# A change to a kernel

A Trainium2 kernel in raw Bass. Each change is traced through the code before it is run; then its result is given, and at the end why.

## The inputs

From the reference program:

~~~python
kernel_name = 'mk_macaron_d2_jaxref_r8_7d0402'
~~~

The reference program's inputs, by name, type and shape:

~~~text
L0_attn_x: float32 [8, 256, 128]
L0_attn_ln_scale: float32 [128]
L0_attn_ln_bias: float32 [128]
L0_attn_W_hidden: float32 [128, 512]
L0_attn_b_hidden: float32 [512]
L0_attn_W_qk: float32 [128, 128]
L0_attn_b_qk: float32 [128]
L0_attn_os_weight: float32 [2, 128]
L0_attn_os_bias: float32 [2, 128]
L0_attn_W_out: float32 [256, 128]
L0_attn_b_out: float32 [128]
L0_ffn_norm_scale: float32 [128]
L0_ffn_w_router: float32 [8, 128]
L0_ffn_w_up: float32 [8, 512, 128]
L0_ffn_w_down: float32 [8, 128, 256]
L1_attn_wq: float32 [128, 64]
L1_attn_bq: float32 [64]
L1_attn_wk: float32 [128, 64]
L1_attn_bk: float32 [64]
L1_attn_wv: float32 [128, 128]
L1_attn_bv: float32 [128]
L1_attn_wo: float32 [128, 128]
L1_attn_bo: float32 [128]
L1_ffn_norm_scale: float32 [128]
L1_ffn_w_router: float32 [8, 128]
L1_ffn_w_up: float32 [8, 704, 128]
L1_ffn_w_down: float32 [8, 128, 352]
~~~

## The kernel

This version passes the check below. Parts that the changes do not touch are left out, as marked.

~~~python
import concourse.bass as bass
from concourse import mybir
from contextlib import ExitStack
F32 = mybir.dt.float32
F32R = mybir.dt.float32r
BF16 = mybir.dt.bfloat16
I32 = mybir.dt.int32
ALU = mybir.AluOpType
ACT = mybir.ActivationFunctionType
AX = mybir.AxisListType
P = 128
NT = 512
TB = NT // P
NB = 4
E = 8
SEQ = 256
HID = 256
HIDDEN = (256, 352)
CHUNKS = (2, 3)
PAD = 32
RING = 6
AHEAD = 4
HEADS, F, G = 16, 4, 8
LAYER = (0, 0, 1, 1)
BIAS = 2 * HID + 2 * P
HUGE = 3.0e38
GROUPS = [[0], [1], [2], [3]]
STEP = [[0, 1, 2, 3], [0, 1, 2, 3], [0, 1, 2, 3], [0, 1, 2, 3]]
NG = len(GROUPS)
GROUP_OF = [[g for b in range(NB) for g in STEP[s] if b in GROUPS[g]] for s in range(4)]
TILES = [(2 * NT * len(g) + E * (P - 1)) // P for g in GROUPS]
CH = [TB * len(g) for g in GROUPS]
PARTS = [(s, g) for s in range(4) for g in STEP[s]]
START = [{}, {}, {}, {}]
SLOTS = 0
for s_, g_ in PARTS:
    START[s_][g_] = SLOTS
    SLOTS += TILES[g_]
LAYER1 = START[2][STEP[2][0]]
PHASE = [(s, g) for s, g in PARTS for _ in range(TILES[g])]
ROUNDS = [(s, g, a, min(4, TILES[g] - a)) for s, g in PARTS for a in range(0, TILES[g], 4)]
END_ROUND = [START[s][g] + a + n for s, g, a, n in ROUNDS]
ROUND_OF = [r for r, (s, g, a, n) in enumerate(ROUNDS) for _ in range(n)]
GATHER = 3
STORE = 3
DOWN = 2
ROWS_AT = 2
LOAD_ROWS = 3
LEAD = 38
LAG = (3, 25, 9, 15, 2)
COMBINE = (((8, 10),),
# ... lines 52 to 54 left out
ATTENTION = (({3: 11, 4: 11, 5: 12, 6: 12, 7: 14, 8: 15, 9: 16, 10: 17, 11: 18, 12: 19, 13: 19, 14: 20, 15: 21},),
             None,
             ({3: 13, 4: 14, 5: 15, 6: 16, 7: 17, 8: 18, 9: 18, 10: 18, 11: 19, 12: 19, 13: 22, 14: 22, 15: 23, 16: 24, 17: 26, 18: 27, 19: 27, 20: 29, 21: 30},),
             None)
ROUTE = (({"stats": 3, "guess": 3, "root": 8, "norm": 8, "skip": 15, "z": 9, "score": 12, "first": 12, "second": 15, "rank": 17, "assign": 17, "weights": 25, "scatter": 23},
          {"stats": 8, "guess": 10, "root": 11, "norm": 16, "skip": 17, "z": 20, "score": 23, "first": 23, "second": 23, "rank": 24, "assign": 24, "weights": 27, "scatter": 30},
# ... lines 61 to 64 left out
WAY = ((1, 2, 0, 0), (0, 0, 0, 0), (0, 0, 0, 0), (0, 0, 0, 0), (0, 0, 0, 0))
SPAN = 60
FIRST_SLOT = -30
END_SLOT = SLOTS + 14
ROUND_AT = [START[s][g] + a - ROWS_AT for s, g, a, n in ROUNDS]
LOAD_AT = [t - LOAD_ROWS for t in ROUND_AT]
def end_of(s, b):
    g = GROUP_OF[max(s, 0)][b]
    late = LAG[s + 1] * GROUPS[g].index(b)
    return (START[0][g] - LEAD if s < 0 else START[s][g] + TILES[g]) + late
def chains(t):
    return [(s, b, t - end_of(s, b)) for s in range(-1, 4) for b in range(NB) if 0 <= t - end_of(s, b) < SPAN]
def t_stages(s, b, o):
    return [j for j, at in ATTENTION[s][WAY[s + 1][b]].items() if at == o]
def route_at(s1, b):
    return ROUTE[s1][WAY[s1][b]]
def combine_at(s, b):
    return COMBINE[s][WAY[s + 1][b]]
# ... lines 83 to 92 left out
UP_TURN = []
for n_, (s_, g_) in enumerate(PHASE):
    UP_TURN += [(n_, "both")] if LAYER[s_] == 0 else [(n_, "gate"), (n_, "up")]
UP_BANK = {turn: q for q, turn in enumerate(UP_TURN)}
LATE = 8
LAST = PARTS[-1]
LATE_AT = START[LAST[0]][LAST[1]] + LATE
LATE_TILES = TILES[LAST[1]] - LATE
LATE_T, LATE_STORE, LATE_LOAD = (LATE_AT - LATE + at for at in (-8, -7, -6))
LATE_MATRIX = [LATE_AT - LATE + at for at in (1, 2, 8, 11, 12, 13, 14)]
LATE_SUM = {SLOTS - 1: (0, 1), SLOTS: (2, 3), SLOTS + DOWN: tuple(range(4, LATE_TILES))}
class Links:
    def __init__(self, eng, sem):
        self.eng, self.sem, self.n = eng, sem, 0
    def __call__(self, ins):
        self.n += 1
        ins.then_inc(self.sem, 1)
        self.eng.wait_ge(self.sem, self.n)
def after(eng, sem, count):
    if count > 0:
        eng.wait_ge(sem, count)
def macaron(nc, x, up0, down0, up1, down1a, down1b, router, norm, att0_w, att0_qk, att0_out, att0_cols,
            att1_w, att1_out, bias_rows, out):
    ctx = ExitStack()
    with ctx:
        def sb(name, cols, dt=F32, rows=P):
            return ctx.enter_context(nc.sbuf_tensor(name, [rows, cols], dt))
        def sem(name):
            return ctx.enter_context(nc.semaphore(name))
        def bank(name):
            return ctx.enter_context(nc.psum_tensor(name, [P, NT], F32))
# ... lines 124 to 128 left out
        X = sb("x_res", NB * NT)
        Z = sb("rms_out", NB * NT)
# ... lines 131 to 136 left out
        R = [region[:, i * NT:(i + 1) * NT] for i in range(8)]
# ... lines 138 to 173 left out
        wsum = sb("w_sum", TB)
        w1 = [sb(f"w_first{b}", TB) for b in range(NB)]
        w2 = [sb(f"w_second{b}", TB) for b in range(NB)]
        pick = [sb(f"picked{g}", CH[g] * 2 * E) for g in range(NG)]
        chosen = [sb(f"chosen{g}", (CH[g] + 1) * E, BF16) for g in range(NG)]
        JT = max(CH)
        over_tile = sb("over_tile", E * JT)
        n_tiles = sb("n_tiles", E)
        end_tile = sb("end_tile", E)
        base = sb("base", E)
        row_of = sb("row_of", max(CH) * E)
        row_pick = sb("row_pick", max(CH) * 2 * E)
        pos_f = sb("rows_of_f", 2 * max(CH))
        rows_1 = sb("rows_from_one", 2 * TB)
        pos = [sb(f"rows_of{g}", CH[g] * 2, I32) for g in range(NG)]
        is_end = sb("is_end", max(TILES) * E)
        eid_f = sb("expert_f", max(TILES))
        eid = [sb(f"expert{g}", TILES[g], I32) for g in range(NG)]
        ident = sb("ident", P)
        ones = sb("ones", P)
# ... lines 194 to 200 left out
        prio = sb("priority", TB * E)
        tile_no = sb("tile_no", max(TILES) * E)
        tile_rows = sb("tile_rows", E * JT)
        zeros = sb("zeros", NT)
        brows = sb("bias_rows", BIAS, BF16, rows=3)
        bias_v, bias_o0, bias_qkv, bias_o1 = (brows[:, a:z] for a, z in ((0, HID), (HID, HID + P), (HID + P, 2 * HID + P), (2 * HID + P, BIAS)))
        wr = sb("router", 2 * E)
        wn = sb("norm", 2)
        w_hid = sb("a0_hidden", 2 * HID)
        w_qk = sb("a0_qk", P)
        w_o0 = sb("a0_out", 2 * P)
        cols0 = sb("a0_cols", 9)
        w_qkv = sb("a1_qkv", 2 * P)
        w_o1 = sb("a1_out", P)
        U = [bank(f"up_gate{i}") for i in range(3)]
        Y = [bank(f"y{i}") for i in range(2)]
        S = [bank(f"side{i}") for i in range(3)]
        xg_d = [nc.dram_tensor(f"rows_dram{g}", [TILES[g] * P, P], F32, kind="Internal").ap() for g in range(NG)]
        y_d = [nc.dram_tensor(f"y_dram{g}", [TILES[g] * P, P], F32, kind="Internal").ap() for g in range(NG)]
        early_d = nc.dram_tensor("y_early", [(LATE + 1) * P, P], F32, kind="Internal").ap()
        late_d = nc.dram_tensor("late_rows_dram", [4 * TB, P], F32, kind="Internal").ap()
        x_loaded = [sem(f"x_loaded{b}") for b in range(NB)]
        norm_loaded = sem("norm_loaded")
        small_loaded = sem("small_loaded")
        up_loaded = [sem(f"up_loaded{i}") for i in range(RING)]
        bias_loaded = sem("bias_loaded")
        down_loaded = sem("down_loaded")
        down1_loaded = sem("down1_loaded")
        zero_stored = [sem(f"zero_stored{g}") for g in range(NG)]
        scattered = [sem(f"scattered{g}") for g in range(NG)]
        rows_loaded = [sem(f"rows_loaded{i}") for i in range(4)]
        y_stored = [sem(f"y_stored{i}") for i in range(4)]
        gathered = [[sem(f"gathered{b}_{h}") for h in range(2)] for b in range(NB)]
        out_stored = sem("out_stored")
        late_stored, late_loaded, early_zero = sem("late_stored"), sem("late_loaded"), sem("early_zero")
        late_ready, late_T, late_copied, late_matrix, late_sum = sem("late_ready"), sem("late_T"), sem("late_copied"), sem("late_matrix"), sem("late_sum")
        zeros_ready = sem("zeros_ready")
        consts, const_base, const_pe = sem("consts"), sem("const_base"), sem("const_pe")
        bias_split = sem("bias_split")
        rows_T, rows_ready, s2_free = sem("rows_T"), sem("rows_ready"), sem("s2_free")
        gate_done, up_done = sem("gate_done"), sem("up_done")
        silu_done, mult_done = sem("silu_done"), sem("mult_done")
        down_done, y_done = sem("down_done"), sem("y_done")
        x_done, combined = [sem(f"x_done{s}") for s in range(4)], sem("combined")
        ln1_var, ln1_rstd = sem("ln1_var"), sem("ln1_rstd")
        yn_ready, ynT_ready, xT_ready = sem("yn_ready"), sem("ynT_ready"), sem("xT_ready")
        proj_ready, proj_used = sem("proj_ready"), sem("proj_used")
        qk_ready, sim_ready, relu_ready, sq_ready = sem("qk_ready"), sem("sim_ready"), sem("relu_ready"), sem("sq_ready")
        av_ready, og_ready, ao_ready = sem("av_ready"), sem("og_ready"), sem("ao_ready")
        qkv_ready, min_ready, v_ready, exp_ready = sem("qkv_ready"), sem("min_ready"), sem("v_ready"), sem("exp_ready")
        phi_ready, kv_ready, hi_ready, lo_ready, kcum_ready, den_used = sem("phi_ready"), sem("kv_ready"), sem("hi_ready"), sem("lo_ready"), sem("kcum_ready"), sem("den_used")
        cum_ready, cum_used = sem("cum_ready"), sem("cum_used")
        att_ready, attT_ready, attT_used = sem("att_ready"), sem("attT_ready"), sem("attT_used")
        b_var, b_rstd, z_ready, skip_done = sem("b_var"), sem("b_rstd"), sem("z_ready"), sem("skip_done")
        onehot_ready = sem("onehot_ready")
        zT_ready, score_ready, d_ready, th_ready = sem("zT_ready"), sem("score_ready"), sem("d_ready"), sem("th_ready")
        chosen_ready, rank_ready, pos_ready, eid_ready = sem("chosen_ready"), sem("rank_ready"), sem("pos_ready"), sem("eid_ready")
        skip_ready, dve_link = sem("skip_ready"), sem("dve_link")
        def xs(t, b, at=0, n=NT):
            return t[:, b * NT + at:b * NT + at + n]
        def tiles(ap, cols=P):
            return ap.rearrange("p (t c) -> p t c", c=cols)
        def over(ap, n):
            return ap.unsqueeze(2).to_broadcast([ap.shape[0], ap.shape[1], n])
        def last_of(s, b):
            return b == GROUPS[GROUP_OF[s][b]][-1]
        def gidx(s, g):
            return PARTS.index((s, g)) + 1
        def turns(s, g):
            return sum(g in STEP[i] for i in range(s + 1))
        block = ctx.enter_context(nc.Block())
        @block.sync
        def _(sp):
            def load_x(b):
                sp.dma_start(tiles(xs(X, b)), x[b * NT:(b + 1) * NT, :].rearrange("(t p) d -> p t d", p=P)).then_inc(x_loaded[b], 16)
            def store_zeros(g):
                view = xg_d[g].rearrange("(p t) d -> p t d", p=P)
                for a in range(0, TILES[g], 4):
                    n = min(4, TILES[g] - a)
                    sp.dma_start(view[:, a:a + n, :], tiles(zeros[:, 0:n * P])).then_inc(zero_stored[g], 16)
            load_x(0)
            sp.dma_start(wn[:, :], norm).then_inc(norm_loaded, 16)
            sp.dma_start(wr[:, :], router).then_inc(norm_loaded, 16)
            sp.wait_ge(zeros_ready, 1)
            store_zeros(0)
            load_x(1)
            sp.dma_start(dn0[:, :], down0).then_inc(down_loaded, 16)
            load_x(2)
            load_x(3)
            sp.dma_start(stage[:, :], bias_rows).then_inc(bias_loaded, 16)
            for dst, src in ((w_hid, att0_w), (w_qk, att0_qk), (w_o0, att0_out), (cols0, att0_cols), (w_qkv, att1_w), (w_o1, att1_out)):
                sp.dma_start(dst[:, :], src).then_inc(small_loaded, 16)
            store_zeros(1)
            def load_rows(r):
                if r == 0:
                    return
                s, g, a, n = ROUNDS[r]
                sp.wait_ge(scattered[g], 16 * 2 * CH[g] * turns(s, g))
                if r >= 4:
                    sp.wait_ge(s2_free, S2_TURN["rows", r - 4])
                sp.dma_start(tiles(xg[r % 4][:, 0:n * P]), xg_d[g][a * P:(a + n) * P, :].rearrange("(t p) d -> p t d", p=P)).then_inc(rows_loaded[r % 4], 16)
            def load_up(n):
                s, g = PHASE[n]
                l = LAYER[s]
                w = 2 * HIDDEN[l]
                a = n - START[s][g]
                if a == 0:
                    sp.wait_ge(eid_ready, gidx(s, g))
                if n >= RING:
                    sp.wait_ge(gate_done, n - RING + 1)
                    after(sp, up_done, n - RING + 1 - LAYER1)
                v = sp.value_load(eid[g][0:1, a:a + 1], min_val=0, max_val=E - 1)
                sp.dma_start(upW[n % RING][:, 0:w], (up0, up1)[l][:, bass.ds(v * w, w)]).then_inc(up_loaded[n % RING], 16)
            def slot(t):
                if 0 <= t + AHEAD < SLOTS:
                    load_up(t + AHEAD)
                for r in range(len(ROUNDS)):
                    s, g, a, n = ROUNDS[r]
                    if (s, g) == LAST and a >= LATE:
                        continue
                    if END_ROUND[r] + (STORE if (s, g) != LAST else 1) - 1 == t:
                        y_to = early_d if (s, g) == LAST else y_d[g]
                        sp.wait_ge(y_done, r + 1)
                        sp.dma_start(y_to[a * P:(a + n) * P, :].rearrange("(t p) d -> p t d", p=P), tiles(ysb[r % 4][:, 0:n * P])).then_inc(y_stored[r % 4], 16)
                for r in range(len(ROUNDS)):
                    if LOAD_AT[r] == t:
                        load_rows(r)
                for g in range(2, NG):
                    if t == 10 * g - 18:
                        store_zeros(g)
                if t == LATE_STORE:
                    sp.wait_ge(late_copied, 1)
                    sp.dma_start(late_d, late_rows[:, :]).then_inc(late_stored, 16)
                if t == LATE_LOAD:
                    sp.wait_ge(late_stored, 16)
                    sp.dma_start(late_all[:, :], late_d.rearrange("a p -> (a p)").unsqueeze(0).to_broadcast([P, 4 * NT])).then_inc(late_loaded, 16)
                if t == 32:
                    sp.dma_start(dn1a[:, :], down1a).then_inc(down1_loaded, 16)
                    sp.dma_start(dn1b[:, :], down1b).then_inc(down1_loaded, 16)
                    sp.dma_start(early_d[LATE * P:, :], zeros[:, 0:P]).then_inc(early_zero, 16)
                for s, b, o in chains(t):
                    if s == 3 and o == combine_at(s, b)[1]:
                        sp.wait_ge(x_done[s], b + 1)
                        sp.dma_start(out[b * NT:(b + 1) * NT, :].rearrange("(t p) d -> p t d", p=P), tiles(xs(X, b))).then_inc(out_stored, 16)
            for t in range(FIRST_SLOT, END_SLOT):
                slot(t)
            sp.wait_ge(out_stored, 16 * NB)
        @block.gpsimd
        def _(pool):
# ... lines 350 to 359 left out
            pool.memset(ones_b[:, :], 1.0)
            pool.memset(mhalf[:, :], -0.5)
            for e in range(E):
                pool.memset(tiles(prio[:, :], E)[:, :, e:e + 1], float(E - e))
            for j in range(max(TILES)):
                pool.memset(tile_no[:, j * E:(j + 1) * E], float(j))
            for j in range(JT):
                pool.memset(tiles(tile_rows[:, :], JT)[:, :, j:j + 1], float(j * P))
            for g in range(NG):
                last = pool.memset(chosen[g][:, CH[g] * E:(CH[g] + 1) * E], 0.0)
            last.then_inc(consts, 1)
            pool.wait_ge(const_base, 5)
            pool.affine_select(out=ident[:, :], in_=ident[:, :], compare_op=ALU.not_equal, fill=1.0, base=0,
                               pattern=[[-1, P]], channel_multiplier=1).then_inc(consts, 1)
            pool.affine_select(out=row1[:, :], in_=row1[:, :], compare_op=ALU.is_gt, fill=0.0, base=0,
                               pattern=[[0, 1]], channel_multiplier=1).then_inc(consts, 1)
            pool.affine_select(out=row2[:, :], in_=row2[:, :], compare_op=ALU.is_gt, fill=0.0, base=-1,
                               pattern=[[0, 1]], channel_multiplier=1).then_inc(consts, 1)
            pool.affine_select(out=tri[:, :], in_=tri[:, :], compare_op=ALU.is_ge, fill=0.0, base=0,
                               pattern=[[1, P]], channel_multiplier=-1).then_inc(consts, 1)
            pool.affine_select(out=before_me[:, :], in_=before_me[:, :], compare_op=ALU.is_gt, fill=0.0, base=0,
                               pattern=[[1, P]], channel_multiplier=-1).then_inc(consts, 1)
            pool.wait_ge(consts, 7)
            pool.tensor_copy(before_b[:, :], before_me[:, :]).then_inc(const_pe, 1)
            def pace(t):
                if 1 < t <= SLOTS:
                    pool.wait_ge(silu_done, t - 1)
            def route(s1, b, o, t):
                k = NB * s1 + b + 1
                g = GROUP_OF[s1][b]
                if o == route_at(s1, b)["root"]:
                    pool.wait_ge(b_var, k)
                    pool.tensor_tensor(b_rs[:, :], b_ve[:, :], mhalf[:, :], ALU.pow).then_inc(b_rstd, 1)
                c = o - route_at(s1, b)["scatter"]
                if last_of(s1, b) and 0 <= c < CH[g]:
                    if c == 0:
                        pool.wait_ge(pos_ready, gidx(s1, g))
                        if turns(s1, g) == 1:
                            pool.wait_ge(zero_stored[g], 16 * ((TILES[g] + 3) // 4))
                    pace(t)
                    for at in (2 * c, 2 * c + 1):
                        pool.indirect_dma_start(out=xg_d[g], out_offset=bass.IndirectOffsetOnAxis(ap=pos[g][:, at:at + 1], axis=0),
                                                in_=xs(Z, GROUPS[g][c // TB], c % TB * P, P), in_offset=None,
                                                bounds_check=TILES[g] * P - 1, oob_is_err=False).then_inc(scattered[g], 16)
            def gather(s, b, o, t):
                g = GROUP_OF[s][b]
                c = o - GATHER
                if (s, g) == LAST:
                    return
                if 0 <= c < TB:
                    if c == 0:
                        for r in range(len(ROUNDS)):
                            if ROUNDS[r][0:2] == (s, g):
                                pool.wait_ge(y_stored[r % 4], 16 * (r // 4 + 1))
                        after(pool, combined, NB * s + b - 1)
                    pace(t)
                    i = TB * GROUPS[g].index(b) + c
                    for k2 in range(2):
                        at = 2 * i + k2
                        pool.indirect_dma_start(out=gath[b % 2][:, (TB * k2 + c) * P:(TB * k2 + c + 1) * P], out_offset=None,
                                                in_=y_d[g], in_offset=bass.IndirectOffsetOnAxis(ap=pos[g][:, at:at + 1], axis=0),
                                                bounds_check=TILES[g] * P - 1, oob_is_err=False).then_inc(gathered[b][c // 2], 16)
            def gather_early(c):
                s, g = LAST
                b = GROUPS[g][0]
                if c == 0:
                    for r in range(len(ROUNDS)):
                        if ROUNDS[r][0:2] == LAST and ROUNDS[r][2] < LATE:
                            pool.wait_ge(y_stored[r % 4], 16 * (r // 4 + 1))
                    pool.wait_ge(early_zero, 16)
                    pool.wait_ge(late_ready, 1)
                    pool.wait_ge(combined, NB * s + b - 1)
                for k2 in range(2):
                    at = 2 * c + k2
                    pool.indirect_dma_start(out=gath[b % 2][:, (TB * k2 + c) * P:(TB * k2 + c + 1) * P], out_offset=None,
                                            in_=early_d, in_offset=bass.IndirectOffsetOnAxis(ap=early_pos[:, at:at + 1], axis=0),
                                            bounds_check=(LATE + 1) * P - 1, oob_is_err=False).then_inc(gathered[b][c // 2], 16)
            def attention(l, j, ka):
                if j == 5:
                    pool.wait_ge(ln1_var, ka + 4 * l)
                    pool.tensor_tensor(a_rs[:, :], a_ve[:, :], mhalf[:, 0:TB], ALU.pow).then_inc(ln1_rstd, 1)
                if l == 1 and j in (13, 14, 15, 16):
                    t = j - 13
                    if t == 0:
                        pool.wait_ge(phi_ready, ka)
                    if t % 2 == 0:
                        pool.wait_ge(v_ready, 2 * ka - 1 + t // 2)
                    kk = R[0][:, t * P + 64:(t + 1) * P].rearrange("p (h f) -> p h f", f=F)
                    vv = R[1][:, t * P:(t + 1) * P].rearrange("p (h g) -> p h g", g=G)
                    pool.tensor_tensor(R[3 + t].rearrange("p (h f g) -> p h f g", f=F, g=G),
                                       kk.unsqueeze(3).to_broadcast([P, HEADS, F, G]),
                                       vv.unsqueeze(2).to_broadcast([P, HEADS, F, G]), ALU.mult).then_inc(kv_ready, 1)
            def slot(t):
                for s, b, o in chains(t):
                    if s in (0, 2):
                        for j in t_stages(s, b, o):
                            attention(s // 2, j, b + 1)
                    if s < 3:
                        route(s + 1, b, o, t)
                    if s >= 0:
                        gather(s, b, o, t)
                if 0 <= t - LATE_AT - GATHER < TB:
                    gather_early(t - LATE_AT - GATHER)
# ... lines 463 to 465 left out
        def _(act):
            def store_y(r):
                n = ROUNDS[r][3]
                act.wait_ge(down_done, r + 1)
                if r >= 4:
                    act.wait_ge(y_stored[r % 4], 16 * (r // 4))
                act.activation(ysb[r % 4][:, 0:n * P], Y[r % 2][:, 0:n * P], ACT.Copy).then_inc(y_done, 1)
            def silu(n):
                l = LAYER[PHASE[n][0]]
                w = CHUNKS[l] * P
                act.wait_ge(gate_done, n + 1)
                src = U[UP_BANK[n, "both" if l == 0 else "gate"] % 3][:, 0:w]
                act.activation(hid[n % 4][:, 0:w], src, ACT.Silu).then_inc(silu_done, 1)
            def rows(r):
                s, g, a, n = ROUNDS[r]
                act.wait_ge(rows_T, r + 1)
                act.activation(xgT[r % 3][:, 0:n * P], S[2][:, 0:n * P], ACT.Copy, scale=wn[:, LAYER[s]:LAYER[s] + 1]).then_inc(s2_free, 1)
            def route(s1, b, o):
                l = LAYER[s1]
                k = NB * s1 + b + 1
                if o == route_at(s1, b)["z"]:
                    act.wait_ge(zT_ready, k)
                    act.activation(zT[:, :], S[2][:, :], ACT.Copy, scale=wn[:, l:l + 1]).then_inc(s2_free, 1)
                if o == route_at(s1, b)["skip"] + 1:
                    act.wait_ge(z_ready, k)
                    act.wait_ge(skip_ready, k)
                    for c in range(TB):
                        last = act.activation(xs(X, b, c * P, P), xs(X, b, c * P, P), ACT.Identity, scale=b_mul[:, c:c + 1], bias=b_add[:, c:c + 1])
                    last.then_inc(skip_done, 1)
                if o == route_at(s1, b)["rank"]:
                    act.wait_ge(d_ready, k)
                    if l == 0:
                        act.activation(th[:, 0:TB], lg[:, 0:TB], ACT.Tanh, scale=0.5).then_inc(th_ready, 1)
                    else:
                        act.activation(th[:, :], lg[:, :], ACT.Tanh, scale=0.5).then_inc(th_ready, 1)
            def attention(l, j, ka):
                if j == 7:
                    act.wait_ge(ynT_ready, ka + 4 * l)
                    if l == 0:
                        act.activation(xT[:, :], S[1][:, :], ACT.Identity, scale=cols0[:, 0:1], bias=cols0[:, 1:2]).then_inc(xT_ready, 1)
                    else:
                        act.activation(xT[:, :], S[1][:, :], ACT.Copy).then_inc(xT_ready, 1)
                if l == 0:
                    for i in {8: (0, 1), 9: (2, 3), 10: (4,)}.get(j, ()):
                        act.wait_ge(proj_ready, 5 * ka - 4 + i)
                        dst, src, bias = ((R[0], S[0], cols0[:, 2:3]), (R[2], S[1], cols0[:, 3:4]), (R[3], S[0], cols0[:, 4:5]),
                                          (R[4], S[1], 0.0), (R[5], S[0], 0.0))[i]
                        act.activation(dst, src[:, :], ACT.Silu, bias=bias).then_inc(proj_used, 1)
                    if j in (11, 12):
                        q = j - 11
                        act.wait_ge(sim_ready, 2 * ka - 1 + q)
                        act.activation(R[6 + q], S[1 - q][:, :], ACT.Relu, scale=1.0 / SEQ).then_inc(relu_ready, 1)
                else:
                    if j in (10, 13):
                        q = (j - 10) // 3
                        if q == 0:
                            act.wait_ge(min_ready, 2 * ka - 1)
                        else:
                            act.wait_ge(phi_ready, ka)
                        act.activation(tiles(R[1][:, q * SEQ:(q + 1) * SEQ]), tiles(S[q][:, :], 2 * P)[:, :, P:2 * P], ACT.Copy).then_inc(v_ready, 1)
                    if j == 11:
                        act.wait_ge(min_ready, 2 * ka)
                        act.activation(R[2], R[2], ACT.Exp).then_inc(exp_ready, 1)
                        act.activation(spare[:, 1:2], ones[:, 0:1], ACT.Silu)
                    if j in (13, 14, 15, 16):
                        t = j - 13
                        act.wait_ge(kv_ready, 4 * ka - 3 + t)
                        act.activation(kv_hi[t][:, :], R[3 + t], ACT.Copy).then_inc(hi_ready, 1)
                    if j == 20:
                        act.wait_ge(attT_ready, ka)
                        act.activation(R[1], S[1][:, :], ACT.Copy).then_inc(attT_used, 1)
            def slot(t):
                if 0 <= t < SLOTS:
                    silu(t)
                if t == LATE_T:
# ... lines 541 to 562 left out
        def _(dve):
            link = Links(dve, dve_link)
            def mult(n):
                l = LAYER[PHASE[n][0]]
                w = CHUNKS[l] * P
                dve.wait_ge(silu_done, n + 1)
                if l == 0:
                    u = U[UP_BANK[n, "both"] % 3][:, w:2 * w]
                else:
                    dve.wait_ge(up_done, n + 1 - LAYER1)
                    u = U[UP_BANK[n, "up"] % 3][:, 0:w]
                h = hid[n % 4][:, 0:w]
                dve.tensor_tensor(h, u, h, ALU.mult).then_inc(mult_done, 1)
            def stats(b, st):
                for t in range(TB):
                    last = dve.bn_stats(st[:, 6 * t:6 * t + 6], xs(X, b, t * P, P))
                link(last)
            def variance(st, mv, ve, eps2, first):
                for t in range(TB):
                    last = dve.bn_aggr(mv[:, 2 * t:2 * t + 2], st[:, 6 * t:6 * t + 6])
                link(last)
                var = mv[:, 1:2 * TB:2]
                ins = dve.tensor_scalar(ve[:, 0:TB], var, 1e-5, None, ALU.add)
                if eps2 is not None:
                    link(ins)
                    both = ve[:, TB:2 * TB] if first else ve[:, 0:TB]
                    ins = dve.scalar_tensor_tensor(both, ve[:, 0:TB], eps2, var, ALU.mult, ALU.add)
                return ins
            def normalise(dst, b, mv, rs):
                for c in range(TB):
                    last = dve.tensor_scalar(dst[:, c * P:(c + 1) * P], xs(X, b, c * P, P), mv[:, 2 * c:2 * c + 1], rs[:, c:c + 1],
                                             ALU.subtract, ALU.mult)
                return last
            def combine(s, b, o):
                for h in range(2):
                    if o != combine_at(s, b)[h]:
                        continue
                    dve.wait_ge(gathered[b][h], 16 * TB * (s + 1))
                    if h == 0:
                        dve.wait_ge(skip_done, NB * s + b + 1)
                    for k2, wk in ((0, w1[b]), (1, w2[b])):
                        for c in (2 * h, 2 * h + 1):
                            last = dve.scalar_tensor_tensor(xs(X, b, c * P, P), gath[b % 2][:, (TB * k2 + c) * P:(TB * k2 + c + 1) * P], wk[:, c:c + 1],
                                                            xs(X, b, c * P, P), ALU.mult, ALU.add)
                        if k2 == 0:
                            link(last)
                    if h == 0:
                        link(last)
                        continue
                    last.then_inc(combined, 1)
                    dve.wait_ge(combined, NB * s + b + 1)
                    if (s, GROUP_OF[s][b]) == LAST:
                        dve.wait_ge(late_sum, 1)
                        dve.tensor_tensor(xs(X, b), xs(X, b), S[0][:, :], ALU.add).then_inc(x_done[s], 1)
                    elif s in (1, 3):
                        dve.memset(spare[:, 0:1], 0.0).then_inc(x_done[s], 1)
            def route(s1, b, o):
                l = LAYER[s1]
                k = NB * s1 + b + 1
                g = GROUP_OF[s1][b]
                c0 = TB * GROUPS[g].index(b)
                v = lambda t: tiles(t[:, :], E)
                picked = pick[g][:, :].rearrange("p (c k e) -> p c k e", k=2, e=E)
                oh1, oh2 = (picked[:, c0:c0 + TB, i, :] for i in range(2))
                at = route_at(s1, b)
                if o == at["stats"]:
                    if s1 == 0:
                        dve.wait_ge(x_loaded[b], 16)
                    else:
                        dve.wait_ge(x_done[s1 - 1], b + 1)
                    stats(b, b_st)
                if o == at["guess"]:
                    variance(b_st, b_mv, b_ve, 1e-6, True).then_inc(b_var, 1)
                mu = b_mv[:, 0:2 * TB:2]
                if o == at["norm"]:
                    dve.wait_ge(b_rstd, k)
                    normalise(xs(Z, b), b, b_mv, b_rs[:, TB:2 * TB]).then_inc(z_ready, 1)
                if o == at["skip"]:
                    after(dve, skip_done, k - 1)
                    dve.tensor_scalar(b_mul[:, :], b_rs[:, 0:TB], 0.5, 1.0, ALU.mult, ALU.add)
# ... lines 643 to 672 left out
                if o == route_at(s1, b)["weights"]:
                    weights(l, b, k)
                    if (s1, g) == LAST:
                        link(dve.tensor_reduce(late_no[:, LATE_TILES:], before_me[:, :].unsqueeze(1), AX.X, ALU.add))
                        for j in range(LATE_TILES):
                            last = dve.tensor_scalar(late_no[:, j:j + 1], late_no[:, LATE_TILES:], -1.0, float((LATE + j + 1) * P - 1), ALU.mult, ALU.add)
                        link(last)
                        dve.tensor_copy(late_cols[:, 2 * TB:3 * TB], w1[b][:, :])
                        dve.tensor_copy(late_cols[:, 3 * TB:], w2[b][:, :]).then_inc(late_ready, 1)
            def late_tile(j):
                if j == 0:
                    dve.wait_ge(late_loaded, 16)
                m = late_m[j][:, :]
                dve.scalar_tensor_tensor(m, late_all[:, 0:NT], late_no[:, j:j + 1], late_all[:, 2 * NT:3 * NT], ALU.is_equal, ALU.mult)
                after(dve, late_matrix, j)
                link(dve.scalar_tensor_tensor(late_m2[:, :], late_all[:, NT:2 * NT], late_no[:, j:j + 1], late_all[:, 3 * NT:], ALU.is_equal, ALU.mult))
                dve.tensor_tensor(m, m, late_m2[:, :], ALU.add).then_inc(late_matrix, 1)
            def assign(s1, b, o):
                g = GROUP_OF[s1][b]
                picked = pick[g][:, :].rearrange("p (c k e) -> p c k e", k=2, e=E)
                if o == route_at(s1, b)["assign"] and last_of(s1, b):
                    n = CH[g]
                    t = TILES[g]
                    dve.wait_ge(rank_ready, gidx(s1, g))
                    total = S[2][:, n * E:(n + 1) * E]
# ... lines 698 to 710 left out
                    if (s1, g) == LAST:
                        dve.tensor_scalar(early_pos[:, :], pos_f[:, 0:2 * n], float(LATE * P), None, ALU.min)
                        dve.tensor_copy(late_cols[:, 0:2 * TB].rearrange("p (k c) -> p k c", c=TB), pos_f[:, 0:2 * n].rearrange("p (c k) -> p k c", k=2))
                    ended = tiles(is_end[0:1, 0:t * E], E)
                    link(dve.tensor_tensor(ended, end_tile[0:1, :].unsqueeze(1).to_broadcast([1, t, E]), tiles(tile_no[0:1, 0:t * E], E), ALU.is_le))
                    link(dve.tensor_reduce(eid_f[0:1, 0:t], ended, AX.X, ALU.add))
                    dve.tensor_scalar(eid[g][0:1, :], eid_f[0:1, 0:t], float(E - 1), None, ALU.min).then_inc(eid_ready, 1)
                    if s1 == 0 and b == 0:
                        onehot()
            def onehot():
                link(dve.tensor_scalar(rows_1[:, :], pos_f[:, 0:2 * TB], 1.0, None, ALU.add))
                for c in range(TB):
                    last = dve.tensor_scalar(R[c], R[4], rows_1[:, 2 * c:2 * c + 1], None, ALU.is_equal)
                link(last)
                for c in range(TB):
                    last = dve.scalar_tensor_tensor(R[c], R[4], rows_1[:, 2 * c + 1:2 * c + 2], R[c], ALU.is_equal, ALU.add)
                last.then_inc(onehot_ready, 1)
            def weights(l, b, k):
# ... lines 729 to 732 left out
                else:
# ... lines 734 to 737 left out
                    link(dve.reciprocal(wsum[:, :], wsum[:, :]))
                    link(dve.tensor_scalar(w1[b][:, :], wsum[:, :], 0.5, None, ALU.mult))
                    link(dve.tensor_tensor(w2[b][:, :], w1[b][:, :], lg[:, TB * E:TB * (E + 1)], ALU.mult))
            def attention(l, s, j, b, ka):
# ... lines 742 to 747 left out
                if j == 4:
                    variance(a_st, a_mv, a_ve, 1e-5 if l == 0 else None, False).then_inc(ln1_var, 1)
                if j == 6:
                    dve.wait_ge(ln1_rstd, ka + 4 * l)
# ... lines 752 to 769 left out
                else:
                    if j in (9, 10):
                        q = j - 9
                        dve.wait_ge(qkv_ready, 2 * ka - 1 + q)
                        dve.tensor_scalar(tiles(R[2][:, q * SEQ:(q + 1) * SEQ]), tiles(S[q][:, :], 2 * P)[:, :, 0:P], 0.0, None,
                                          ALU.min).then_inc(min_ready, 1)
                    if j == 12:
# ... lines 777 to 781 left out
                    if j == 15:
# ... lines 783 to 785 left out
                        link(dve.tensor_reduce(den[:, :], kden[:, :].rearrange("p (a f) -> p a f", f=F), AX.X, ALU.add))
                        link(dve.tensor_scalar(den[:, :], den[:, :], 1e-6, None, ALU.add))
                        link(dve.reciprocal(rden[:, :], den[:, :]))
                    if j in (16, 17, 18, 19):
# ... lines 790 to 801 left out
                    if j == 21:
                        dve.wait_ge(ao_ready, NB + ka)
                        dve.tensor_tensor(xs(X, b), xs(X, b), S[0][:, :], ALU.add).then_inc(x_done[s], 1)
            def slot(t):
                if 0 <= t < SLOTS:
                    mult(t)
                for j in range(LATE_TILES):
# ... lines 809 to 831 left out
        def _(pe):
            def claim(kind, *key):
                after(pe, s2_free, S2_TURN[(kind, *key)] - 1)
            held = {}
            def down(n):
# ... lines 837 to 848 left out
                if l == 1:
                    last = pe.matmul(y, hid[n % 4][0:96, 2 * P:3 * P], dn1b[:, bass.ds(v * P, P)], start=False, stop=True)
                if n + 1 == END_ROUND[r]:
                    last.then_inc(down_done, 1)
            def bank_free(q):
                if q < 3:
                    return
                n, kind = UP_TURN[q - 3]
                if kind == "gate":
                    pe.wait_ge(silu_done, n + 1)
                else:
                    pe.wait_ge(mult_done, n + 1)
            def up(n):
# ... lines 862 to 878 left out
                if l == 0:
                    q = UP_BANK[n, "both"]
                    bank_free(q)
                    for i, at in enumerate((w, w + P, 0, P)):
                        last = pe.matmul(U[q % 3][:, i * P:(i + 1) * P], upW[n % RING][:, at:at + P], rows_, start=True, stop=True)
                    last.then_inc(gate_done, 1)
                else:
                    for kind, at, done in (("gate", w, gate_done), ("up", 0, up_done)):
                        q = UP_BANK[n, kind]
                        bank_free(q)
                        for c in range(3):
                            last = pe.matmul(U[q % 3][:, c * P:(c + 1) * P], upW[n % RING][:, at + c * P:at + (c + 1) * P], rows_, start=True, stop=True)
                        last.then_inc(done, 1)
            def rows(r):
# ... lines 893 to 905 left out
            def route(s1, b, o):
                l = LAYER[s1]
                k = NB * s1 + b + 1
                g = GROUP_OF[s1][b]
                if o == route_at(s1, b)["z"]:
                    pe.wait_ge(z_ready, k)
                    claim("z", s1, b)
                    for t in range(TB):
                        last = pe.transpose(S[2][:, t * P:(t + 1) * P], xs(Z, b, t * P, P), ident[:, :])
                    last.then_inc(zT_ready, 1)
                if o == route_at(s1, b)["score"]:
                    claim("score", s1, b)
                    for t in range(TB):
                        last = pe.matmul(S[2][:, t * E:(t + 1) * E], zT[:, t * P:(t + 1) * P], wr[:, l * E:(l + 1) * E], start=True, stop=True)
                    last.then_inc(score_ready, 1)
                if o == route_at(s1, b)["rank"] and last_of(s1, b):
                    n = CH[g]
                    pe.wait_ge(chosen_ready, k)
                    claim("rank", s1, b)
                    pe.matmul(S[2][:, 0:(n + 1) * E], before_b[:, :], chosen[g][:, :], start=True, stop=False)
                    for c in range(n):
                        col = chosen[g][:, c * E:(c + 1) * E].unsqueeze(1).to_broadcast([P, n - c, E])
                        last = pe.matmul(tiles(S[2][:, (c + 1) * E:(n + 1) * E], E), ones_b[:, :], col, start=False, stop=(c == n - 1))
                    last.then_inc(rank_ready, 1)
            def attention(l, j, ka):
# ... lines 931 to 938 left out
                if l == 0:
# ... lines 940 to 947 left out
                    if j in (9, 10):
                        q = j - 9
                        pe.wait_ge(proj_used, 5 * ka - 3 + q)
                        pe.matmul(tiles(S[1 - q][:, :], HID), ones_b[0:3, :], bias_v.unsqueeze(1).to_broadcast([3, 2, HID]), start=True, stop=False)
                        for t in range(2):
                            last = pe.matmul(S[1 - q][:, t * HID:(t + 1) * HID], xT[:, (2 * q + t) * P:(2 * q + t + 1) * P], w_hid[:, 0:HID], start=False, stop=(t == 1))
                        last.then_inc(proj_ready, 1)
                    if j in (10, 11):
# ... lines 956 to 970 left out
                    if j == 15:
                        pe.wait_ge(og_ready, 2 * ka)
                        pe.matmul(tiles(S[1][:, :]), ones_b[0:3, :], bias_o0.unsqueeze(1).to_broadcast([3, TB, P]), start=True, stop=False)
                        for t in range(TB):
                            for c in range(2):
                                last = pe.matmul(S[1][:, t * P:(t + 1) * P], R[2 + c][:, t * P:(t + 1) * P], w_o0[:, c * P:(c + 1) * P], start=False, stop=(t == TB - 1 and c == 1))
                        last.then_inc(ao_ready, 1)
                else:
                    if j in (8, 9):
                        q = j - 8
                        pe.wait_ge(xT_ready, NB + ka)
                        pe.matmul(tiles(S[q][:, :], 2 * P), ones_b[0:3, :], bias_qkv.unsqueeze(1).to_broadcast([3, 2, 2 * P]), start=True, stop=False)
                        for t in range(2):
                            last = pe.matmul(S[q][:, t * 2 * P:(t + 1) * 2 * P], xT[:, (2 * q + t) * P:(2 * q + t + 1) * P], w_qkv[:, :], start=False, stop=(t == 1))
                        last.then_inc(qkv_ready, 1)
                    if j == 14:
                        pe.wait_ge(phi_ready, ka)
                        o = S[0][:, 0:TB * 64].rearrange("p (q t c) -> p t q c", t=2, c=64)
                        k_of = R[0].rearrange("p (q t c) -> p t q c", t=2, c=P)
                        pe.matmul(tiles(S[0][:, 0:TB * 64], 64), tri[:, :], tiles(R[0])[:, :, 64:P], start=True, stop=False)
                        pe.matmul(o[:, 1], ones[:, :], k_of[:, 0, :, 64:P], start=False, stop=True).then_inc(kcum_ready, 1)
                    if j in (15, 16, 17, 18):
                        t = j - 15
# ... lines 994 to 1000 left out
                        o = S[(t + 1) % 2][:, :]
                        pe.matmul(o, tri_r[:, :], kv_hi[t][:, :], start=True, stop=False)
                        last = pe.matmul(o, tri_r[:, :], kv_lo[t][:, :], start=False, stop=(t % 2 == 0))
                        if t % 2:
                            pe.matmul(o, ones_r[:, :], kv_hi[t - 1][:, :], start=False, stop=False)
                            last = pe.matmul(o, ones_r[:, :], kv_lo[t - 1][:, :], start=False, stop=True)
                        last.then_inc(cum_ready, 1)
                    if j == 20:
# ... lines 1009 to 1012 left out
                    if j == 21:
                        pe.wait_ge(attT_used, ka)
                        pe.matmul(tiles(S[0][:, :]), ones_b[0:3, :], bias_o1.unsqueeze(1).to_broadcast([3, TB, P]), start=True, stop=False)
                        for t in range(TB):
                            last = pe.matmul(S[0][:, t * P:(t + 1) * P], R[1][:, t * P:(t + 1) * P], w_o1[:, :], start=False, stop=(t == TB - 1))
                        last.then_inc(ao_ready, 1)
            def late(j):
                r = ROUND_OF[LATE_AT + j]
                a = (LATE + j) % 4
                if j == 0:
                    pe.wait_ge(late_copied, 1)
# ... lines 1024 to 1032 left out
            def slot(t):
# ... lines 1034 to 1037 left out
                if t == LATE_T:
                    pe.wait_ge(x_done[2], NB)
                    pe.wait_ge(late_ready, 1)
                    pe.transpose(S[0][0:4 * TB, 0:P], late_cols[:, :], ident[:, :]).then_inc(late_T, 1)
# ... lines 1042 to 1057 left out
_OUTS = [((8, 256, 128), "float32")]
def kernel(**inputs):
# ... lines 1060 to 1063 left out
    def up(w):
        e, h2, d = w.shape
        return w.transpose(2, 0, 1).reshape(d, e * h2)
    def down(w, first, rows, chunks):
        part = w[:, :, first:first + rows * chunks]
        e, d, _ = part.shape
        return part.transpose(2, 0, 1).reshape(chunks, rows, e, d).transpose(1, 2, 0, 3).reshape(rows, -1)
    def cols(*vectors):
        return np.stack(vectors, axis=1)
# ... lines 1073 to 1094 left out
    for name, a in arrays.items():
        a = np.ascontiguousarray(a)
        feed[f"in_{name}"] = a
        args.append(nc.dram_tensor(f"in_{name}", a.shape, mybir.dt.from_np(a.dtype), kind="ExternalInput").ap())
    args.append(nc.dram_tensor("out", [2048, P], F32, kind="ExternalOutput").ap())
# ... lines 1100 to 1103 left out
~~~

## The check

Each version is built for the chip and then run in the instruction-level simulator with its race detector on. The run must end, and the outputs must be finite and agree with the reference within bounds. A version can fail by a data race, a semaphore race, a deadlock, NaN or inf, wrong values, a read of memory that it has not written, or a refusal by the build. The simulator fills memory that was never written with NaN and refuses most reads of bytes that still belong to an earlier tile.

## Change 1, to the kernel above

~~~diff
--- before.py
+++ after.py
@@ -381,9 +381,12 @@
                                pattern=[[1, P]], channel_multiplier=-1).then_inc(consts, 1)
             pool.wait_ge(consts, 7)
             pool.tensor_copy(before_b[:, :], before_me[:, :]).then_inc(const_pe, 1)
-            def pace(t):
-                if 1 < t <= SLOTS:
-                    pool.wait_ge(silu_done, t - 1)
+            flights = []
+            def in_flight(sem, count):
+                flights.append((sem, count))
+            def wait_for_second_last():
+                for sem, count in flights[-2:-1]:
+                    pool.wait_ge(sem, count)
             def route(s1, b, o, t):
                 k = NB * s1 + b + 1
                 g = GROUP_OF[s1][b]
@@ -396,11 +399,12 @@
                         pool.wait_ge(pos_ready, gidx(s1, g))
                         if turns(s1, g) == 1:
                             pool.wait_ge(zero_stored[g], 16 * ((TILES[g] + 3) // 4))
-                    pace(t)
                     for at in (2 * c, 2 * c + 1):
+                        wait_for_second_last()
                         pool.indirect_dma_start(out=xg_d[g], out_offset=bass.IndirectOffsetOnAxis(ap=pos[g][:, at:at + 1], axis=0),
                                                 in_=xs(Z, GROUPS[g][c // TB], c % TB * P, P), in_offset=None,
                                                 bounds_check=TILES[g] * P - 1, oob_is_err=False).then_inc(scattered[g], 16)
+                        in_flight(scattered[g], 16 * (2 * CH[g] * (turns(s1, g) - 1) + at + 1))
             def gather(s, b, o, t):
                 g = GROUP_OF[s][b]
                 c = o - GATHER
@@ -412,13 +416,14 @@
                             if ROUNDS[r][0:2] == (s, g):
                                 pool.wait_ge(y_stored[r % 4], 16 * (r // 4 + 1))
                         after(pool, combined, NB * s + b - 1)
-                    pace(t)
                     i = TB * GROUPS[g].index(b) + c
                     for k2 in range(2):
                         at = 2 * i + k2
+                        wait_for_second_last()
                         pool.indirect_dma_start(out=gath[b % 2][:, (TB * k2 + c) * P:(TB * k2 + c + 1) * P], out_offset=None,
                                                 in_=y_d[g], in_offset=bass.IndirectOffsetOnAxis(ap=pos[g][:, at:at + 1], axis=0),
                                                 bounds_check=TILES[g] * P - 1, oob_is_err=False).then_inc(gathered[b][c // 2], 16)
+                        in_flight(gathered[b][c // 2], 16 * (TB * s + 2 * (c % 2) + k2 + 1))
             def gather_early(c):
                 s, g = LAST
                 b = GROUPS[g][0]
@@ -431,9 +436,11 @@
                     pool.wait_ge(combined, NB * s + b - 1)
                 for k2 in range(2):
                     at = 2 * c + k2
+                    wait_for_second_last()
                     pool.indirect_dma_start(out=gath[b % 2][:, (TB * k2 + c) * P:(TB * k2 + c + 1) * P], out_offset=None,
                                             in_=early_d, in_offset=bass.IndirectOffsetOnAxis(ap=early_pos[:, at:at + 1], axis=0),
                                             bounds_check=(LATE + 1) * P - 1, oob_is_err=False).then_inc(gathered[b][c // 2], 16)
+                    in_flight(gathered[b][c // 2], 16 * (TB * s + 2 * (c % 2) + k2 + 1))
             def attention(l, j, ka):
                 if j == 5:
                     pool.wait_ge(ln1_var, ka + 4 * l)
~~~

### Trace

**Step 1. The hunks in order.**
- Hunk 1 removes `pace(t)`, the Pool wait on `silu_done` at `t - 1`, and adds a Python list `flights` with two helpers. No buffer is touched.
- Hunk 2, `route`: `pace(t)` goes. Each scatter into `xg_d[g]` is preceded by `wait_for_second_last()` and recorded as `scattered[g]` with count `16 * (2 * CH[g] * (turns(s1, g) - 1) + at + 1)`.
- Hunk 3, `gather`: the same treatment on `gathered[b][c // 2]`, with `16 * (TB * s + 2 * (c % 2) + k2 + 1)`. The destination is still `gath[b % 2]`.
- Hunk 4, `gather_early`: the same count formula. It had no `pace` before.

**Step 2. Are the scatter counts reachable?** `GROUPS` holds one block per group, so `CH[g]` = 4, and `STEP` lists every group in each step, so `turns(s1, g)` = s1 + 1. One turn issues `at` = 0..7, eight DMAs of +16, or 128 in all.
- Step 0: `at` = 0 records 16, `at` = 3 records 64, `at` = 7 records 128.
- Step 3: `at` = 0 records 16 · (24 + 1) = 400, and `at` = 7 records 512.

SP's `sp.wait_ge(scattered[g], 16 * 2 * CH[g] * turns(s, g))` also gives 128 and 512. Each recorded count equals the increments of all scatters on that semaphore up to and including the recorded one, so no count is out of reach.

**Step 3. Are the gather counts reachable?** Each half `gathered[b][h]` receives c = 2h and 2h + 1, two DMAs each, so four per step. For s = 0 the counts are 16, 32, 48, 64. For s = 2 they are 16 · 9 = 144 up to 192. The combine wait `16 * TB * (s + 1)` gives 64 and 192 for the same steps. For `LAST` = (3, 3), `gather` returns before recording, and `gather_early` issues c = 0..3 with s = 3: counts 208, 224, 240, 256 on each half, against a combine wait of 256. These agree. Pool cannot wait for ever on a DMA it already issued, so the new waits bring no deadlock.

**Step 4. What does the slice select?** `flights[-2:-1]` on an empty list is empty, and on a list of one entry it is also empty. With two entries it is the older one. So the first two scatters issue freely. Before the third, Pool waits on the first, while the second has no wait of its own. In steady state, before DMA k, the wait names DMA k - 2, and DMA k - 1 may still be in flight.

**Step 5. Can that wait be met by the wrong increments?** Take the first group to scatter, g = 0 at s1 = 0:
- `at` = 0: no wait, issue, `then_inc(scattered[0], 16)`, recorded as 16.
- `at` = 1: no wait, issue, `then_inc(scattered[0], 16)`, recorded as 32.
- `at` = 2: `pool.wait_ge(scattered[0], 16)`.

At that wait two DMAs are outstanding, and both increment `scattered[0]`. The value 16 is reached by the first alone, by the second alone, or by a mixture of their single-engine increments. The question is whether anything orders the completion of `at` = 0 before that of `at` = 1. The Trainium skill's DMA page says that two DMAs through the same engine are not ordered in completion, that nothing orders DMAs across the 16 engines, and that when two DMAs in flight share one semaphore an intermediate wait can pass before the earlier one has landed. It asks for one semaphore per in-flight slot. Both scatters come from Pool's queue, but that alone does not order their increments of `scattered[0]`. No printed line between the two supplies a completion wait. This suspicion stays open and becomes a finding: a wait that different increments can meet.

**Step 6. Does a middle trip close it?** At `at` = 5 the pending record is `at` = 3 with count 64. The earlier wait for `at` = 2 was on 48 with `at` = 3 already in flight, so that wait is no firmer than the first. When Pool waits for 64, `at` = 3 and `at` = 4 are both out, five DMAs having been issued, or 80 increments. 64 is below 80, so the wait is partial again. Every wait within one turn has one extra DMA on the same semaphore.

**Step 7. The gathers.** Take s = 0, b = 0, half 0. Before c = 1, k2 = 0 the record is (c = 0, k2 = 0), `gathered[0][0]` >= 16, with (c = 0, k2 = 1) in flight on the same semaphore: the same fault. Before c = 2, k2 = 0 the record is (c = 1, k2 = 0) at 48, with the fourth DMA in flight. Before c = 2, k2 = 1 the record is the fourth at 64, while the later DMA is on `gathered[0][1]`; 64 is then the full total for that half, and this one wait is sound. `gather_early` repeats the pattern at 208 to 240.

**Step 8. Do the unchanged waits share this form?** `sp.wait_ge(scattered[g], ...)` and `dve.wait_ge(gathered[b][h], 16 * TB * (s + 1))` ask for the complete total of everything issued so far. `rows_loaded`, `y_stored` and `up_loaded` rotate over four or six semaphores. Those printed forms differ from the new ones: a full total can be met only when every DMA has landed.

**Step 9. Does losing `pace` uncover a memory race?** The waits that go with it are only those on `silu_done`.
- `gath[b % 2]`: block b reuses the buffer of b - 2, and `after(pool, combined, NB * s + b - 1)` remains, covering that block's combine.
- `y_d[g]`: the `y_stored` waits at c = 0 remain.
- `xg_d[g]`: `pos_ready` and the first-turn `zero_stored` wait remain. A later turn's positions follow from x produced after the earlier rows were loaded and used.
- `early_d`: `early_zero`, `y_stored` and `late_ready` remain.

Parts of `assign` and `rows` are left out; nothing printed shows an access that depended on `silu_done` alone. The memory orderings close on these lines.

**Step 10. Does the semaphore fault corrupt data?** The new waits only throttle issue. The data consumers use the full totals of step 8, so wrong values do not follow from them. The fault concerns the waits themselves.

**Step 11. Forecast.** The counts are right, no operand changes, and the data orderings hold. What remains is step 5: the third scatter's `scattered[0] >= 16` with two unordered +16 DMAs outstanding, on the first scatter turn and on every later one. It stands on every schedule and precedes any gather. The only way past it is a detector that takes one queue's DMAs as completing in order, which the Trainium skill does not grant. A semaphore race is expected.

Verdict before the run: it fails with a semaphore race (chance of passing: 14 in 100).

### Result

The version failed with a semaphore race.

~~~text
SemaphoreRace: Pool (I-4205) waits for semaphore $119 scattered0 >= 16, which can be met by Pool (I-4199) (incremented it to 16) and also by Pool (I-4202) (incremented it to 32): on hardware the wait may pass after either.
~~~

## Trying a fix

Step 5 found this: I-4199 and I-4202 are the scatters at = 0 and 1, I-4205 holds the wait before at = 2, and $119 is `scattered[0]`. One repair is to await only complete totals. Waiting once per pair for the last record does so, and also mends steps 6 and 7.

~~~diff
--- before.py
+++ after.py
@@ -385,6 +385,6 @@
             def in_flight(sem, count):
                 flights.append((sem, count))
-            def wait_for_second_last():
-                for sem, count in flights[-2:-1]:
+            def wait_for_last():
+                for sem, count in flights[-1:]:
                     pool.wait_ge(sem, count)
             def route(s1, b, o, t):
@@ -400,6 +400,6 @@
                         if turns(s1, g) == 1:
                             pool.wait_ge(zero_stored[g], 16 * ((TILES[g] + 3) // 4))
+                    wait_for_last()
                     for at in (2 * c, 2 * c + 1):
-                        wait_for_second_last()
                         pool.indirect_dma_start(out=xg_d[g], out_offset=bass.IndirectOffsetOnAxis(ap=pos[g][:, at:at + 1], axis=0),
                                                 in_=xs(Z, GROUPS[g][c // TB], c % TB * P, P), in_offset=None,
@@ -418,7 +418,7 @@
                         after(pool, combined, NB * s + b - 1)
                     i = TB * GROUPS[g].index(b) + c
+                    wait_for_last()
                     for k2 in range(2):
                         at = 2 * i + k2
-                        wait_for_second_last()
                         pool.indirect_dma_start(out=gath[b % 2][:, (TB * k2 + c) * P:(TB * k2 + c + 1) * P], out_offset=None,
                                                 in_=y_d[g], in_offset=bass.IndirectOffsetOnAxis(ap=pos[g][:, at:at + 1], axis=0),
@@ -435,7 +435,7 @@
                     pool.wait_ge(late_ready, 1)
                     pool.wait_ge(combined, NB * s + b - 1)
+                wait_for_last()
                 for k2 in range(2):
                     at = 2 * c + k2
-                    wait_for_second_last()
                     pool.indirect_dma_start(out=gath[b % 2][:, (TB * k2 + c) * P:(TB * k2 + c + 1) * P], out_offset=None,
                                             in_=early_d, in_offset=bass.IndirectOffsetOnAxis(ap=early_pos[:, at:at + 1], axis=0),
~~~

Both DMAs of a pair increment one semaphore, and the last record is its complete total, so no subset meets the wait. The next pair is issued afterwards, leaving at most two DMAs in flight, as the change intended. Pool awaits only DMAs already issued, so no deadlock arises. The remaining risk is an ordering that `pace` supplied to a left-out line and that the first message hid; the printed data dependencies make it small. Chance of passing: 88 in 100.

The patched version passed the check.

The run confirms that waiting once per pair for its complete total removes the race, and that no fault hidden behind it fails the check; the patched version was not run on a chip. The at-most-two limit stays. It adds more order than needed: both DMAs of a pair must land before the next starts, so the change's overlap of a pair's second DMA with the next pair's first is lost. No printed wait of this form remains.

## Why change 1 failed

The rule that decides, where the increments are all DMAs': an increment that a wait did not count is harmless only when it is ordered after the wait or after the increments the wait counted. The second scatter's is neither: Pool issued it before the wait and with no wait for the first scatter, and the Trainium skill's DMA page says that nothing orders DMAs across the 16 engines. Before the change Pool paced itself on `silu_done` and took no partial count of its own DMAs.

On a chip the wait really could pass early, letting a third DMA start while the named one is unfinished. The printed consumers wait for full totals, so no data fault follows from the printed lines (not run).

The trace in hindsight. The forecast was right, and step 5 decided it.

Step 6 is false in "Every wait within one turn has one extra DMA on the same semaphore". In the very first turn, that of group 0, `at` = 0 and `at` = 1 get no wait from `wait_for_second_last()`. Where the preceding pair used another semaphore, the wait before `at` = 1 names that pair's last DMA, already a full total; step 7 finds such a sound wait at 64.

The other counts recompute correctly: 128 and 512, 144 to 192, 208 to 256, 64 against 80. Step 9's remark on later turns' positions leans partly on left-out lines; the patched version, which also runs without `pace`, passed. The first result settles the doubt in step 11: the detector does not take one queue's DMAs as completing in order.

To carry over. When a change throttles DMAs by waiting on an intermediate count, list every DMA outstanding on that semaphore at the wait. If a DMA that the count leaves out can add to it before the counted ones have landed, the wait can pass early. A count that takes in every outstanding DMA is safe, as in the patch.
